# A change to a kernel

A Trainium2 kernel in Tile for eight cores. Each change is traced through the code before it is run; then its result is given, and at the end why.

## The inputs

From the reference program:

~~~python
kernel_name = 'mk_seq_preln_d1_jaxref_r8_61f6dc'
_drawn_inputs = setup_float32
def setup_float32(seed: int=0):
    np.random.seed(seed)
    _w = jnp.asarray
    def _L0_attn_setup():
        import jax, jax.numpy as jnp
        import numpy as np
        N_HEADS = 16
        HEAD_DIM = 64
        ROPE_THETA = 10000.0
        EPS = 1e-06
        def _rmsnorm(x, w):
            rms = jnp.sqrt(jnp.mean(jnp.square(x), axis=-1, keepdims=True) + EPS)
            return x / rms * w
        def _rope(x, cos, sin):
            x1, x2 = jnp.split(x, 2, axis=-1)
            return jnp.concatenate([x1 * cos - x2 * sin, x1 * sin + x2 * cos], axis=-1)
        key = jax.random.key(0)
        ks = jax.random.split(key, 3)
        B, T, C = (2, 256, 128)
        x = jax.random.normal(ks[0], (B, T, C), dtype=jnp.float32)
        wqkv = jax.random.normal(ks[1], (3 * N_HEADS * HEAD_DIM, C), dtype=jnp.float32) * C ** (-0.5)
        wo = jax.random.normal(ks[2], (C, N_HEADS * HEAD_DIM), dtype=jnp.float32) * (N_HEADS * HEAD_DIM) ** (-0.5)
        q_norm_w = jnp.ones((HEAD_DIM,), dtype=jnp.float32)
        k_norm_w = jnp.ones((HEAD_DIM,), dtype=jnp.float32)
        return {'x': x, 'wqkv': wqkv, 'wo': wo, 'q_norm_w': q_norm_w, 'k_norm_w': k_norm_w}
    _L0_attn_in = _L0_attn_setup()
    def _L0_ffn_setup():
        import math
        import jax, jax.numpy as jnp
        import numpy as np
        NUM_EXPERTS = 16
        TOP_K = 2
        CAPACITY_FACTOR = 1.25
        key = jax.random.key(0)
        k1, k2, k3, k4 = jax.random.split(key, 4)
        d, dff, E = (128, 512, NUM_EXPERTS)
        x = jax.random.normal(k1, (4, 256, d), dtype=jnp.float32)
        router_w = jax.random.normal(k2, (E, d), dtype=jnp.float32) * d ** (-0.5)
        router_b = jnp.zeros((E,), dtype=jnp.float32)
        w1 = jax.random.normal(k3, (E, d, dff), dtype=jnp.float32) * 0.02
        b1 = jnp.zeros((E, dff), dtype=jnp.float32)
        w2 = jax.random.normal(k4, (E, dff, d), dtype=jnp.float32) * 0.02
        b2 = jnp.zeros((E, d), dtype=jnp.float32)
        return {'x': x, 'router_w': router_w, 'router_b': router_b, 'w1': w1, 'b1': b1, 'w2': w2, 'b2': b2}
    _L0_ffn_in = _L0_ffn_setup()
    _d = {'L0_attn_x': _L0_attn_in['x'], 'L0_attn_wqkv': _L0_attn_in['wqkv'], 'L0_attn_wo': _L0_attn_in['wo'], 'L0_attn_q_norm_w': _L0_attn_in['q_norm_w'], 'L0_attn_k_norm_w': _L0_attn_in['k_norm_w'], 'L0_ffn_router_w': _L0_ffn_in['router_w'], 'L0_ffn_router_b': _L0_ffn_in['router_b'], 'L0_ffn_w1': _L0_ffn_in['w1'], 'L0_ffn_b1': _L0_ffn_in['b1'], 'L0_ffn_w2': _L0_ffn_in['w2'], 'L0_ffn_b2': _L0_ffn_in['b2']}
    _x0 = _d['L0_attn_x']
    _d['L0_attn_x'] = jax.random.normal(jax.random.fold_in(jax.random.key(0), 1), (8, 512, 128), dtype=_x0.dtype)
    del _x0
    return _d
def setup_float32(seed=0):
    import zlib
    import numpy as np
    out = dict(_drawn_inputs(seed))
    spreads = {'L0_attn_q_norm_w': (1.0, 0.2),
     'L0_attn_k_norm_w': (1.0, 0.2),
     'L0_ffn_router_b': (0.0, 0.294),
     'L0_ffn_b1': (0.0, 0.455),
     'L0_ffn_b2': (0.0, 0.1)}
    factors = {}
    for name, (base, spread) in spreads.items():
        noise = np.random.default_rng([zlib.crc32(name.encode()), seed]).standard_normal(out[name].shape)
        drawn = base * np.exp(spread * noise) if base else spread * noise
        out[name] = jnp.asarray(drawn.astype(out[name].dtype))
    for name, factor in factors.items():
        out[name] = (out[name] * factor).astype(out[name].dtype)
    return out
def setup_inputs():
    return {k: jnp.asarray(v).astype(jnp.bfloat16) for k, v in setup_float32(0).items()}
~~~

## The kernel

This version passes the check below. Parts that the changes do not touch are left out, as marked.

~~~python
import numpy as np
import ml_dtypes
import concourse.bass as bass
import concourse.tile as tile
from concourse import mybir
BF = mybir.dt.bfloat16
F32 = mybir.dt.float32
I32 = mybir.dt.int32
ALU = mybir.AluOpType
ACTF = mybir.ActivationFunctionType
AX = mybir.AxisListType
T, C, H, D, E, F = 512, 128, 16, 64, 16, 512
NT = T // 128
CAP = 640
LIMIT = 60.0
def input_shard_spec():
    return {"L0_attn_x": (("core_a", "core_b", "hbm"), None, None)}
def _consts():
    p = np.arange(128)
    ident = np.eye(128)
    blk = (p[:, None] // 32 == p[None, :] // 32) / 64.0
    tri = (p[None, :] >= p[:, None]).astype(np.float64)
    su = (p[:, None] < p[None, :]).astype(np.float64)
# ... lines 24 to 33 stand in the diff
    qw, kw = ins["L0_attn_q_norm_w"], ins["L0_attn_k_norm_w"]
    rw, rb = ins["L0_ffn_router_w"], ins["L0_ffn_router_b"]
    w1, b1, w2, b2 = ins["L0_ffn_w1"], ins["L0_ffn_b1"], ins["L0_ffn_w2"], ins["L0_ffn_b2"]
# ... lines 37 to 43 stand in the diff
        cp = st.enter_context(tc.sbuf_pool(name="const", bufs=1))
        wks = ExitStack()
        wk = wks.enter_context(tc.sbuf_pool(name="work", bufs=2))
        st.enter_context(tc.manual_schedule(engines={ET.PE, ET.Activation, ET.DVE, ET.Pool}))
        ps = ExitStack()
        ps_s = ps.enter_context(tc.psum_pool(name="ps_s", bufs=2))
        ps_o = ps.enter_context(tc.psum_pool(name="ps_o", bufs=1))
        ps_m = ps.enter_context(tc.psum_pool(name="ps_m", bufs=2))
        V, S, P, X = nc.vector, nc.scalar, nc.gpsimd, nc.tensor
        zt = cp.tile([128, 512], BF, name="zt")
        V.memset(zt[:], 0.0)
        def warm(n):
            pw = ps_m.tile([128, 512], F32, name="m")
            for _ in range(n):
                X.matmul(pw[:], zt[:, 0:128], zt[:], start=True, stop=True)
        warm(8)
        xs = cp.tile([128, NT, C], BF, name="xs")
        nc.sync.dma_start(out=xs[:], in_=x.rearrange("b (p j) c -> p (b j) c", j=NT))
        wrow = cp.tile([4, 32], BF, name="wrow")
        S.dma_start(out=wrow[0:2, :], in_=qw.rearrange("(h i) -> h i", h=2))
        S.dma_start(out=wrow[2:4, :], in_=kw.rearrange("(h i) -> h i", h=2))
        S.preload_act_table_set("natural_log_exp_and_others")
        cb = cp.tile([128, 648], BF, name="cb")
        nc.sync.dma_start(out=cb[:], in_=cb_d[:, 0:648])
        wqk = cp.tile([128, 4, 2, 2, C], BF, name="wqk")
        def load_qk(g):
            for n in range(2):
                for h in range(2):
                    src = wqkv[1024 * n + 256 * g:1024 * n + 256 * g + 256, :].rearrange("(j h i) c -> h j i c", j=4, h=2)[h]
                    nc.sync.dma_start(out=wqk[:, g, n, h, :], in_=src)
        load_qk(0)
        cs = cp.tile([128, 1024], BF, name="cs")
        nc.sync.dma_start(out=cs[:], in_=cb_d[:, 648:648 + 1024])
        wvs = cp.tile([128, 8, C], BF, name="wvs")
        nc.sync.dma_start(out=wvs[:], in_=wqkv[2048:3072, :].rearrange("(n p) c -> p n c", p=128))
        for g in range(1, 4):
            load_qk(g)
        wosb = cp.tile([128, 8, 128], BF, name="wosb")
# ... lines 82 to 89 stand in the diff
        nc.sync.dma_start(out=rbs[:], in_=rb.rearrange("(o e) -> o e", o=1))
        b2sb = cp.tile([16, 128], BF, name="b2sb")
        nc.sync.dma_start(out=b2sb[:], in_=b2[:, :])
        w1sb = cp.tile([128, E, F], BF, name="w1sb")
        w2sb = cp.tile([128, E, 4, C], BF, name="w2sb")
        for q in range(4):
            nc.sync.dma_start(out=w1sb[:, 4 * q:4 * q + 4], in_=w1.rearrange("e d f -> d e f")[:, 4 * q:4 * q + 4])
            nc.sync.dma_start(out=w2sb[:, 4 * q:4 * q + 4], in_=w2.rearrange("e (k p) d -> p e k d", p=128)[:, 4 * q:4 * q + 4])
        ident, blk, tri, su, ones = (cb[:, 128 * i:128 * i + 128] for i in range(5))
        cos, sin = cs[:, 0:512], cs[:, 512:1024]
        pid = nc.gpsimd.partition_id()
        rmask = cp.tile([128, 8], F32, name="rmask")
        nc.gpsimd.dma_start(out=rmask[:], in_=rm_d[bass.ds(pid, 1), :].broadcast_to([128, 8]))
        va = cp.tile([128, NT, H, 65], BF, name="va")
        P.memset(va[:, :, :, 64:65], 1.0)
        st6 = wk.tile([128, NT, 6], F32, name="l1st")
        mv = wk.tile([128, NT, 2], F32, name="l1mv")
        rs = wk.tile([128, NT], F32, name="l1rs")
        for t in range(NT):
            V.bn_stats(out=st6[:, t, :], in_=xs[:, t, :])
        for t in range(NT):
            V.bn_aggr(out=mv[:, t, :], in_=st6[:, t, :])
        S.activation(out=rs[:], in_=mv[:, :, 1], func=ACTF.Ln, bias=1e-5)
        S.activation(out=rs[:], in_=rs[:], func=ACTF.Exp, scale=-0.5)
        wexp = cp.tile([4, 4, 32], BF, name="wexp")
        V.tensor_copy(wexp[:], wrow[:].unsqueeze(1).broadcast_to([4, 4, 32]))
        wf = cp.tile([128, 4], F32, name="wf")
        pr = ps_m.tile([128, 4], F32, name="m")
        X.matmul(pr[:], wexp[:].rearrange("k j i -> k (j i)"), ident[0:4, 0:4], start=True, stop=True)
        xn = cp.tile([128, NT, C], BF, name="xn")
        for t in range(NT):
            (V if t < 3 else P).tensor_scalar(out=xn[:, t, :], in0=xs[:, t, :], scalar1=mv[:, t, 0:1], scalar2=rs[:, t:t + 1], op0=ALU.subtract, op1=ALU.mult)
        S.copy(wf[:], pr[:])
        tab = cp.tile([128, 4, 2, 512], BF, name="tab")
        def table(eng, i):
            tr, hf = ((cos, 0), (sin, 1), (sin, 0), (cos, 1))[i]
            for n in range(2):
                eng.tensor_scalar(out=tab[:, i, n, :], in0=tr, scalar1=wf[:, 2 * n + hf:2 * n + hf + 1], scalar2=0.125 if n == 0 else 1.0, op0=ALU.mult, op1=ALU.mult)
        wqT = cp.tile([128, 4, 2, 2, 128], BF, name="wqT")
        def trans_qk(g, evac):
            pw = ps_m.tile([128, 512], BF, name="m")
            for n in range(4):
                X.transpose(pw[:, 128 * n:128 * n + 128], wqk[:, g, n // 2, n % 2, :], ident)
            evac(wqT[:, g].rearrange("c n h m -> c (n h m)"), pw[:])
        xT = cp.tile([128, T], BF, name="xT")
        pt = ps_m.tile([128, 512], BF, name="m")
        for t in range(NT):
            X.transpose(pt[:, 128 * t:128 * t + 128], xn[:, t, :], ident)
        V.tensor_copy(xT[:].rearrange("c (p j) -> c j p", j=NT), pt[:].rearrange("c (j p) -> c j p", j=NT))
        trans_qk(0, S.copy)
        table(P, 1)
        table(V, 0)
        table(V, 2)
        table(V, 3)
        wvT = cp.tile([128, 1024], BF, name="wvT")
        def trans_v(b, evac):
            pw = ps_m.tile([128, 512], BF, name="m")
            for n in range(4):
                X.transpose(pw[:, 128 * n:128 * n + 128], wvs[:, 4 * b + n, :], ident)
            evac(wvT[:, 512 * b:512 * b + 512], pw[:])
        def v_proj(t, b, evac):
            pv = ps_m.tile([128, 512], F32, name="m")
# ... lines 152 to 158 stand in the diff
            for n in range(4):
                X.transpose(pw[:, 128 * n:128 * n + 128], wosb[:, 4 * b + n, :], ident)
            evac(woT[:, 4 * b:4 * b + 4].rearrange("c n e -> c (n e)"), pw[:])
        def trans_small():
            pr = ps_m.tile([128, 16], BF, name="m")
            X.transpose(pr[:], rwsb[:], ident[0:16, 0:16])
            V.tensor_copy(rwT[:], pr[:])
            pr = ps_m.tile([128, 64], BF, name="m")
            X.transpose(pr[:], b1sb[:], ident[0:64, 0:64])
            V.tensor_copy(b1T[:], pr[:])
        oT = cp.tile([128, 8, T], BF, name="oT")
        RAa = cp.tile([128, 4, 2, 512], BF, name="RAa")
        RBa = cp.tile([128, 4, 2, 512], BF, name="RBa")
        offs = [0, 512, 896, 1152]
        G = [dict() for _ in range(4)]
        def proj(g, hf, evq, evk):
            d = G[g]
            qkx = d["qk%d" % hf] = wk.tile([128, 2, 512], BF, name="qk%d" % hf)
            for n, ev in enumerate((evq, evk)):
                pq = ps_m.tile([128, 512], F32, name="m")
                X.matmul(pq[:], wqT[:, g, n, hf, :], xT[:], start=True, stop=True)
                ev(qkx[:, n, :], pq[:])
        def square(g, hf):
            d = G[g]
            sq = d["sq%d" % hf] = wk.tile([128, 2, 512], BF, name="sq%d" % hf)
            V.tensor_mul(sq[:], d["qk%d" % hf][:], d["qk%d" % hf][:])
        def rope(g):
            d = G[g]
            A, B = d["qk0"], d["qk1"]
            d["t"] = ta, tb, td, te = [wk.tile([128, 2, 512], BF, name=nm) for nm in ("ta", "tb", "td", "te")]
            P.tensor_mul(tb[:], B[:], tab[:, 1])
            V.tensor_mul(ta[:], A[:], tab[:, 0])
            V.tensor_mul(td[:], A[:], tab[:, 2])
            V.tensor_mul(te[:], B[:], tab[:, 3])
        def ssq(g, n):
            d = G[g]
            d["p%d" % n] = pss = ps_m.tile([128, 512], F32, name="m")
            for hf in range(2):
                X.matmul(pss[:], blk, d["sq%d" % hf][:, n, :], start=hf == 0, stop=hf == 1)
        def ln(g, n):
            d = G[g]
            if n == 0:
                d["ln"] = wk.tile([128, 2, 512], F32, name="ln")
            S.activation(out=d["ln"][:, n, :], in_=d["p%d" % n][:], func=ACTF.Ln, bias=1e-6)
        def rstd(g):
            d = G[g]
            d["rr"] = wk.tile([128, 2, 512], BF, name="rr")
            S.activation(out=d["rr"][:], in_=d["ln"][:], func=ACTF.Exp, scale=-0.5)
        def fin_a(g):
            d = G[g]
            ta, tb, td, te = d["t"]
            V.tensor_add(td[:], td[:], te[:])
        def fin_b(g, eng):
            ta, tb, td, te = G[g]["t"]
            eng.tensor_sub(ta[:], ta[:], tb[:])
        def fin_c(g):
            d = G[g]
            ta, tb, td, te = d["t"]
            V.tensor_mul(RBa[:, g], td[:], d["rr"][:])
            V.tensor_mul(RAa[:, g], ta[:], d["rr"][:])
        def scores(g, j):
# ... lines 220 to 223 left out
            w = T - 128 * j
            sp = [ps_s.tile([128, 2, 512], F32, name="s") for _ in range(2)]
            for hf, R in enumerate((RBa, RAa)):
                for h in range(4):
                    b = 32 * h
                    X.matmul(sp[h // 2][:, h % 2, 0:w], R[b:b + 32, g, 1, 128 * j:128 * j + 128], R[b:b + 32, g, 0, 128 * j:T], start=hf == 0, stop=hf == 1, tile_position=(b, 0))
            for hp in range(2):
                S.activation(out=pT[:, 2 * hp:2 * hp + 2, offs[j]:offs[j] + w], in_=sp[hp][:, :, 0:w], func=ACTF.Exp)
        def sel(g, j):
            v = G[g]["pT"][:, :, offs[j]:offs[j] + 128]
            P.affine_select(out=v, in_=v, pattern=[[0, 4], [1, 128]], compare_op=ALU.is_ge, fill=0.0, base=0, channel_multiplier=-1)
        def pv(g, i):
# ... lines 236 to 241 left out
            for h in range(4):
                for j in range(i + 1):
                    o = offs[j] + 128 * (i - j)
                    X.matmul(pov[:, i % 2, h, :], d["pT"][:, h, o:o + 128], va[:, j, 4 * g + h, :], start=j == 0, stop=j == i)
        def norm(g, ip):
# ... lines 247 to 250 left out
            V.tensor_mul(d["ob"][:, 2 * ip:2 * ip + 2], pov[:, :, :, 0:64], rd[:].unsqueeze(3).broadcast_to([128, 2, 4, 64]))
        def pvt(g, ip, last=False):
            d = G[g]
            pt = ps_m.tile([128, 2, 256], BF, name="m")
            for i in range(2):
                for n in range(2):
                    X.transpose(pt[:, n, 128 * i:128 * i + 128], d["ob"][:, 2 * ip + i, 2 * n:2 * n + 2, :].rearrange("p h d -> p (h d)"), ident)
            V.tensor_copy(oT[:, 2 * g:2 * g + 2, 256 * ip:256 * ip + 256], pt[:])
        vc, sc = V.tensor_copy, S.copy
        def proj2(g, hf, pool, nm, evac):
# ... lines 261 to 263 left out
            for n in range(2):
                X.matmul(pq[:, n, :], wqT[:, g, n, hf, :], xT[:], start=True, stop=True)
            evac(qkx[:], pq[:])
        def v_pair(t, b, evac):
            pv = ps_o.tile([128, 2, 512], F32, name="o")
            for u in range(2):
                X.matmul(pv[:, u, :], xT[:, 128 * (t + u):128 * (t + u) + 128], wvT[:, 512 * b:512 * b + 512], start=True, stop=True)
            evac(va[:, t:t + 2, 8 * b:8 * b + 8, 0:64], pv[:].rearrange("p t (h d) -> p t h d", d=64))
        d = G[0]
        proj2(0, 0, ps_s, "s", sc)
        proj2(0, 1, ps_s, "s", vc)
        trans_qk(1, sc)
        square(0, 0)
        d["sq1"] = wk.tile([128, 2, 512], BF, name="sq1")
        S.activation(out=d["sq1"][:], in_=d["qk1"][:], func=ACTF.Square)
        rope(0)
        warm(3)
        trans_v(0, sc)
# ... lines 282 to 289 left out
        proj2(1, 0, ps_o, "o", sc)
        proj(1, 1, sc, sc)
        square(1, 0)
        square(1, 1)
        trans_qk(2, sc)
        warm(6)
        def wo_part(lo, hi, px, stop=False):
            for t in range(NT):
                for n in range(lo, hi):
                    X.matmul(px[:, t, :], oT[:, n, t:T:NT], woT[:, n, :], start=n == 0 and t == 0, stop=stop and t == NT - 1 and n == hi - 1)
        am = cp.tile([4, 1], BF, name="am")
        V.tensor_reduce(out=am[:], in_=wrow[:], op=ALU.max, axis=AX.X, apply_absolute_value=True)
        pam = ps_m.tile([1, 4], F32, name="m")
        X.matmul(pam[:], am[:], ident[0:4, 0:4], start=True, stop=True)
        amx = cp.tile([1, 4], F32, name="amx")
        V.tensor_copy(amx[:], pam[:])
        bq = cp.tile([1, 2], F32, name="bq")
        V.reduce_max(out=bq[:], in_=amx[:].rearrange("o (n h) -> o n h", n=2), axis=AX.X)
        bd2 = cp.tile([1, 1], F32, name="bd2")
        V.tensor_mul(bd2[:], bq[:, 0:1], bq[:, 1:2])
        flag = cp.tile([1, 1], I32, name="flag")
        V.tensor_scalar(out=flag[:], in0=bd2[:], scalar1=LIMIT / 8.0, scalar2=None, op0=ALU.is_gt)
        px = None
        for g in range(4):
            n, m, p = g + 1, g + 2, g - 1
            scores(g, 0)
            if n < 4:
# ... lines 317 to 321 left out
                fin_b(n, P)
# ... lines 323 to 326 left out
                pv(p, 0)
                pv(p, 1)
                norm(p, 0)
            else:
                v_pair(0, 0, sc)
            if g == 3:
                trans_small()
                unsafe = nc.values_load(flag[:], engines=(ET.PE, ET.Activation, ET.DVE, ET.Pool, ET.SP), min_val=0, max_val=1)
            scores(g, 1)
            if n < 4:
                rstd(n)
                fin_a(n)
            sel(g, 1)
            if p >= 0:
                pv(p, 2)
                pv(p, 3)
                if g == 3:
                    norm(p, 1)
                pvt(p, 0)
            else:
                v_pair(2, 0, sc)
            if g == 1:
                trans_qk(3, vc)
            scores(g, 2)
            if m < 4:
                proj(m, 0, sc, vc)
            sel(g, 2)
            if n < 4:
                fin_c(n)
            if m < 4:
                square(m, 0)
            if g == 1:
                trans_v(1, sc)
            if g == 2:
                v_proj(0, 1, sc)
                v_proj(1, 1, vc)
                trans_wo(0, sc)
            if g == 3:
                pvt(p, 1)
                pv(3, 0)
                pv(3, 1)
                norm(3, 0)
                px = ps_m.tile([128, NT, C], F32, name="m")
                wo_part(0, 4, px)
            scores(g, 3)
            sel(g, 3)
            if m < 4:
                proj(m, 1, sc, vc)
                square(m, 1)
            if g == 2:
                v_proj(2, 1, sc)
                v_proj(3, 1, vc)
                trans_wo(1, sc)
            if p >= 0 and g < 3:
                norm(p, 1)
            if g == 3:
                wo_part(4, 6, px)
        pv(3, 2)
        pv(3, 3)
        norm(3, 1)
# ... lines 387 to 393 stand in the diff
        wo_part(6, 8, px, True)
        fks = ExitStack()
        fk = fks.enter_context(tc.sbuf_pool(name="fall", bufs=1))
        with tc.If(unsafe > 0, preferred_fallthrough_block=False):
            fM = fk.tile([128, 896], F32, name="fM")
            P.memset(fM[:], 0.0)
            P.affine_select(out=fM[:], in_=fM[:], pattern=[[-1, 896]], compare_op=ALU.is_ge, fill=-1e30, base=384, channel_multiplier=1)
            with tc.For_i(0, 4, 1) as gi:
                Rg = fk.tile([128, 2, 2, 512], BF, name="fR")
                V.tensor_copy(Rg[:, 0], RAa[:, bass.ds(gi, 1)].rearrange("p g n t -> p (g n) t"))
                V.tensor_copy(Rg[:, 1], RBa[:, bass.ds(gi, 1)].rearrange("p g n t -> p (g n) t"))
                vg = fk.tile([128, NT, 4, 65], BF, name="fv")
                for j in range(NT):
                    V.tensor_copy(vg[:, j], va[:, j, bass.ds(gi * 4, 4), :])
                fob = fk.tile([128, 4, 4, 64], BF, name="ob")
                with tc.For_i(0, 4, 1) as qi:
                    Rq = fk.tile([128, 2, 128], BF, name="fq")
                    V.tensor_copy(Rq[:], Rg[:, :, 0, bass.ds(qi * 128, 128)])
                    for h in range(4):
                        b = 32 * h
                        sp = ps_s.tile([128, 2, 512], F32, name="s")
                        for hf in range(2):
                            X.matmul(sp[:, 0, :], Rq[b:b + 32, hf, :], Rg[b:b + 32, hf, 1, :], start=hf == 0, stop=hf == 1, tile_position=(b, 0))
                        sb = fk.tile([128, 512], F32, name="fs")
                        V.tensor_add(sb[:], sp[:, 0, :], fM[:, bass.ds(384 - qi * 128, 512)])
                        nm = fk.tile([128, 1], F32, name="fm")
                        V.reduce_max(out=nm[:], in_=sb[:], axis=AX.X)
                        V.tensor_scalar(out=nm[:], in0=nm[:], scalar1=-1.0, scalar2=None, op0=ALU.mult)
                        pb_ = fk.tile([128, 512], BF, name="fp")
                        S.activation(out=pb_[:], in_=sb[:], func=ACTF.Exp, bias=nm[:])
                        ptp = ps_o.tile([128, 512], BF, name="o")
                        for j in range(NT):
                            X.transpose(ptp[:, 128 * j:128 * j + 128], pb_[:, 128 * j:128 * j + 128], ident)
                        pts = fk.tile([128, 512], BF, name="ft")
                        V.tensor_copy(pts[:], ptp[:])
                        po = ps_s.tile([128, 2, 512], F32, name="s")
                        for j in range(NT):
                            X.matmul(po[:, 0, 0:65], pts[:, 128 * j:128 * j + 128], vg[:, j, h, :], start=j == 0, stop=j == NT - 1)
                        rd = fk.tile([128, 1], F32, name="frd")
                        V.reciprocal(rd[:], po[:, 0, 64:65])
                        V.tensor_scalar(out=fob[:, bass.ds(qi, 1), h].rearrange("p q d -> p (q d)"), in0=po[:, 0, 0:64], scalar1=rd[:], scalar2=None, op0=ALU.mult)
                for ip in range(2):
                    pt = ps_o.tile([128, 2, 256], BF, name="o")
                    for i in range(2):
                        for n in range(2):
                            X.transpose(pt[:, n, 128 * i:128 * i + 128], fob[:, 2 * ip + i, 2 * n:2 * n + 2, :].rearrange("p h d -> p (h d)"), ident)
                    V.tensor_copy(oT[:, bass.ds(gi * 2, 2), 256 * ip:256 * ip + 256], pt[:])
            wo_part(0, 8, px, True)
        fks.close()
        V.tensor_add(x2[:], px[:], xs[:])
        for t in range(NT):
            V.bn_stats(out=st6[:, t, :], in_=x2[:, t, :])
        for t in range(NT):
            V.bn_aggr(out=mv[:, t, :], in_=st6[:, t, :])
# ... lines 448 to 491 stand in the diff
        for t in range(NT):
# ... lines 493 to 570 stand in the diff
            inc = cc.remote_dma_broadcast_einops(every[:], ob_[:].rearrange("p t c -> p (t c)"), remote_sem=recv, repeat="R p f -> S p R f")
            cc.wait_inc(recv, inc, acquire=[every[:]])
        ov = out.rearrange("b (p j) c -> p b (j c)", j=NT)
        for r in range(2):
            nc.sync.dma_start(out=ov[:, 4 * r:4 * r + 4], in_=every[:, 4 * r:4 * r + 4])
~~~

## The check

Each version is built for the chip and then run in the instruction-level simulator with its race detector on. The run must end, and the outputs must be finite and agree with the reference within bounds. A version can fail by a data race, a semaphore race, a deadlock, NaN or inf, wrong values, a read of memory that it has not written, or a refusal by the build. The simulator fills memory that was never written with NaN and refuses most reads of bytes that still belong to an earlier tile. Tile gives a tile its slot at its first write; tiles of one tag take their slots in the order in which the code first writes them, while other ready work may be reordered; a deadlock over slots is found when the kernel is built.

## Change 1, to the kernel above

~~~diff
--- before.py
+++ after.py
@@ -24,10 +24,16 @@
     ones = np.ones((128, 128))
     ind = (p[:, None] // 32 == np.arange(4)[None, :]) / 64.0
     pad = np.zeros((128, 4))
+    io = np.broadcast_to(1.0 + p[None, :], (128, 128))
     inv = 1.0 / 10000.0 ** (np.arange(0, 64, 2, dtype=np.float32) / 64)
     fr = np.arange(T, dtype=np.float32)[None, :] * inv[p % 32][:, None]
-    allc = np.concatenate([ident, blk, tri, su, ones, ind, pad, np.cos(fr), np.sin(fr)], 1)
+    allc = np.concatenate([ident, blk, tri, su, ones, ind, pad, np.cos(fr), np.sin(fr), io], 1)
     return allc.astype(ml_dtypes.bfloat16)
+ND, NOV = 3, 7
+def _fconsts():
+    p = np.arange(128)
+    thr = np.where(p[:, None] < ND, 1e9, np.array([[128.0, 256.0, 384.0]]))
+    return np.concatenate([thr, np.broadcast_to(np.arange(NOV)[None, :], (128, NOV)), p[:, None]], 1).astype(np.float32)
 def kernel(tc: tile.TileContext, ins: dict, outs: list) -> None:
     nc = tc.nc
     x, wqkv, wo = ins["L0_attn_x"], ins["L0_attn_wqkv"], ins["L0_attn_wo"]
@@ -37,7 +43,7 @@
     out = outs[0]
     cb_d = nc.inline_tensor(_consts(), name="kconst_bf")
     rm_d = nc.inline_tensor(np.tril(np.ones((8, 8), np.float32), -1), name="kconst_rank")
-    idf_d = nc.inline_tensor(np.eye(128, dtype=np.float32), name="kconst_idf")
+    fc_d = nc.inline_tensor(_fconsts(), name="kconst_f32")
     from contextlib import ExitStack
     ET = mybir.EngineType
     with ExitStack() as st:
@@ -82,8 +88,11 @@
         nc.sync.dma_start(out=wosb[:], in_=wo.rearrange("c (n e) -> c n e", e=128))
         b1sb = cp.tile([64, 128], BF, name="b1sb")
         nc.sync.dma_start(out=b1sb[:], in_=b1.rearrange("e (k f) -> (e k) f", f=128))
-        idf = cp.tile([128, 128], F32, name="idf")
-        nc.sync.dma_start(out=idf[:], in_=idf_d[:, :])
+        fc = cp.tile([128, 4 + NOV], F32, name="fc")
+        nc.sync.dma_start(out=fc[:], in_=fc_d[:, :])
+        io = cp.tile([128, 128], BF, name="io")
+        nc.sync.dma_start(out=io[:], in_=cb_d[:, 1672:1800])
+        thr3, i7, icol = fc[:, 0:3], fc[:, 3:3 + NOV], fc[:, 3 + NOV:4 + NOV]
         rwsb = cp.tile([16, C], BF, name="rwsb")
         nc.sync.dma_start(out=rwsb[:], in_=rw[:, :])
         rbs = cp.tile([1, E], BF, name="rbs")
@@ -152,7 +161,7 @@
             X.matmul(pv[:], xT[:, 128 * t:128 * t + 128], wvT[:, 512 * b:512 * b + 512], start=True, stop=True)
             evac(va[:, t, 8 * b:8 * b + 8, 0:64], pv[:].rearrange("p (h d) -> p h d", d=64))
         woT = cp.tile([128, 8, 128], BF, name="woT")
-        rwT = cp.tile([128, 16], F32, name="rwT")
+        rwT = cp.tile([128, 16], BF, name="rwT")
         b1T = cp.tile([128, 64], F32, name="b1T")
         def trans_wo(b, evac):
             pw = ps_m.tile([128, 512], BF, name="m")
@@ -387,7 +396,6 @@
         pvt(3, 0)
         pvt(3, 1)
         x2 = cp.tile([128, NT, C], F32, name="x2")
-        xn2 = cp.tile([128, NT, C], F32, name="xn2")
         st6 = wk.tile([128, NT, 6], F32, name="l2st")
         mv = wk.tile([128, NT, 2], F32, name="l2mv")
         rs = wk.tile([128, NT], F32, name="l2rs")
@@ -448,44 +456,60 @@
         S.activation(out=rs[:], in_=mv[:, :, 1], func=ACTF.Ln, bias=1e-5)
         S.activation(out=rs[:], in_=rs[:], func=ACTF.Exp, scale=-0.5)
         S.preload_act_table_set("gelu_and_others")
-        for t in range(NT):
-            (P if t == 0 else V).tensor_scalar(out=xn2[:, t, :], in0=x2[:, t, :], scalar1=mv[:, t, 0:1], scalar2=rs[:, t:t + 1], op0=ALU.subtract, op1=ALU.mult)
-        x2Tf = cp.tile([128, T], F32, name="x2Tf")
+        warm(7)
+        xc = cp.tile([128, NT, C], F32, name="xc")
+        xh = cp.tile([128, NT, C], BF, name="xh")
+        xl = cp.tile([128, NT, C], BF, name="xl")
+        V.tensor_sub(xc[:], x2[:], mv[:, :, 0:1].broadcast_to([128, NT, C]))
+        rsb = rs[:].unsqueeze(2).broadcast_to([128, NT, C])
+        for u in (0, 2):
+            V.tensor_mul(xh[:, u:u + 2], xc[:, u:u + 2], rsb[:, u:u + 2])
+        P.tensor_mul(xc[:], xc[:], rsb)
         x2T = cp.tile([128, T], BF, name="x2T")
-        pt = ps_m.tile([128, 512], F32, name="m")
-        for t in (1, 2, 3, 0):
-            X.transpose(pt[:, 128 * t:128 * t + 128], xn2[:, t, :], idf[:])
+        pt = ps_m.tile([128, 512], BF, name="m")
+        for t in range(NT):
+            X.transpose(pt[:, 128 * t:128 * t + 128], xh[:, t, :], ident)
         S.copy(x2T[:], pt[:])
-        V.tensor_copy(x2Tf[:], pt[:])
+        V.tensor_sub(xl[:], xc[:], xh[:])
         ps.close()
         wks.close()
         mp = st.enter_context(tc.sbuf_pool(name="moe", bufs=1))
         hp = st.enter_context(tc.sbuf_pool(name="hp", bufs=2))
-        ps_h = st.enter_context(tc.psum_pool(name="ps_h", bufs=4))
-        ps_y = st.enter_context(tc.psum_pool(name="ps_y", bufs=3))
-        ps_r = st.enter_context(tc.psum_pool(name="ps_r", bufs=1))
-        HT = {}
+        ps_h = st.enter_context(tc.psum_pool(name="ps_h", bufs=3))
+        ps_y = st.enter_context(tc.psum_pool(name="ps_y", bufs=2))
+        ps_r = st.enter_context(tc.psum_pool(name="ps_r", bufs=2))
+        ps_c = st.enter_context(tc.psum_pool(name="ps_c", bufs=1))
+        HT, PY = {}, {}
         def up(e, k):
             if k == 0:
                 HT[e] = hp.tile([128, 4, T], BF, name="hT")
             ph = ps_h.tile([128, 512], F32, name="h")
             X.matmul(ph[:], w1sb[:, e, 128 * k:128 * k + 128], x2T[:], start=True, stop=True)
             S.activation(out=HT[e][:, k, :], in_=ph[:], func=ACTF.Gelu, bias=b1T[:, 4 * e + k:4 * e + k + 1])
-        PY = {}
         def down(e, t):
             if t == 0:
                 PY[e] = ps_y.tile([128, NT, C], F32, name="y")
             for k in range(4):
                 X.matmul(PY[e][:, t, :], HT[e][:, k, 128 * t:128 * t + 128], w2sb[:, e, k, :], start=k == 0, stop=k == 3)
+        acc = mp.tile([128, NT, C], F32, name="acc")
+        gt = mp.tile([128, NT, E], F32, name="gt")
         def accum(e):
             for t in range(NT):
-                V.scalar_tensor_tensor(out=acc[:, t, :], in0=PY[e][:, t, :], scalar=gt[:, t, e:e + 1], in1=acc[:, t, :], op0=ALU.mult, op1=ALU.add)
-        for k in range(4):
+                V.scalar_tensor_tensor(out=acc[:, t, :], in0=PY[e][:, t, :], scalar=gt[:, t, e:e + 1], in1=(acc if e else x2)[:, t, :], op0=ALU.mult, op1=ALU.add)
+        for k in range(3):
             up(0, k)
+        xlT = mp.tile([128, T], BF, name="xlT")
+        pt = ps_r.tile([128, 512], BF, name="r")
+        for t in range(NT):
+            X.transpose(pt[:, 128 * t:128 * t + 128], xl[:, t, :], ident)
+        V.tensor_copy(xlT[:], pt[:])
+        up(0, 3)
+        up(1, 0)
         pl = ps_r.tile([128, NT, E], F32, name="r")
         for t in range(NT):
             X.matmul(pl[:, t, :], ones[0:1, :], rbs[:], start=True, stop=False)
-            X.matmul(pl[:, t, :], x2Tf[:, 128 * t:128 * t + 128], rwT[:], start=False, stop=True)
+            X.matmul(pl[:, t, :], x2T[:, 128 * t:128 * t + 128], rwT[:], start=False, stop=False)
+            X.matmul(pl[:, t, :], xlT[:, 128 * t:128 * t + 128], rwT[:], start=False, stop=True)
         lg = mp.tile([128, NT, E], F32, name="lg")
         V.tensor_copy(lg[:], pl[:])
         m8 = mp.tile([128, NT, 8], F32, name="m8")
@@ -493,78 +517,235 @@
             V.max(out=m8[:, t, :], in_=lg[:, t, :])
         mask = mp.tile([128, NT, E], BF, name="mask")
         V.tensor_tensor(out=mask[:], in0=lg[:], in1=m8[:, :, 1:2].broadcast_to([128, NT, E]), op=ALU.is_ge)
+        pre = mp.tile([128, NT + 1, E], BF, name="pre")
+        P.memset(pre[:, 0, :], 0.0)
+        for t in range(NT):
+            V.tensor_add(pre[:, t + 1, :], pre[:, t, :], mask[:, t, :])
+        up(1, 1)
+        down(0, 0)
+        pc = ps_r.tile([128, 2, E], F32, name="r")
+        X.matmul(pc[:, 0, :], su, pre[:, NT, :], start=True, stop=True)
+        X.matmul(pc[:, 1, :], ones, pre[:, NT, :], start=True, stop=True)
+        pos = mp.tile([128, NT, E], F32, name="pos")
+        V.tensor_tensor(out=pos[:], in0=pre[:, 0:NT], in1=pc[:, 0:1, :].broadcast_to([128, NT, E]), op=ALU.add)
+        slot = mp.tile([128, NT, E], BF, name="slot")
+        V.scalar_tensor_tensor(out=slot[:], in0=pos[:], scalar=1.0, in1=mask[:], op0=ALU.add, op1=ALU.mult)
+        SP = mp.tile([128, E, NT, 128], BF, name="SP")
+        def sbuild(e):
+            V.tensor_tensor(out=SP[:, e], in0=io[:].unsqueeze(1).broadcast_to([128, NT, 128]), in1=slot[:, :, e:e + 1].broadcast_to([128, NT, 128]), op=ALU.is_equal)
+        cnt = mp.tile([128, E], F32, name="cnt")
+        V.tensor_copy(cnt[:], pc[:, 1, :])
+        sbuild(ND)
+        sbuild(ND + 1)
+        up(1, 2)
+        down(0, 1)
+        up(1, 3)
+        down(0, 2)
         lsh = mp.tile([128, NT, E], F32, name="lsh")
         ms = mp.tile([128, NT], F32, name="ms")
         V.tensor_add(ms[:], m8[:, :, 0], m8[:, :, 1])
         V.scalar_tensor_tensor(out=lsh[:], in0=ms[:].unsqueeze(2).broadcast_to([128, NT, E]), scalar=-0.5, in1=lg[:], op0=ALU.mult, op1=ALU.add)
-        pos = mp.tile([128, NT, E], F32, name="pos")
-        pm = mp.tile([128, NT, E], F32, name="pm")
-        den = mp.tile([128, NT], F32, name="den")
-        gt = mp.tile([128, NT, E], F32, name="gt")
-        acc = mp.tile([128, NT, C], F32, name="acc")
-        pe_ = mp.tile([128, NT, E], F32, name="pe_")
-        cnt = mp.tile([128, E], F32, name="cnt")
+        th = mp.tile([128, NT, E], F32, name="th")
         call = mp.tile([128, 8, E], F32, name="call")
-        def router_a():
-            S.activation(out=pe_[:], in_=lsh[:], func=ACTF.Tanh)
-            pc = ps_r.tile([128, E], F32, name="r")
+        with tc.collective(replica_groups=[list(range(8))], shared_outs=[call[:]], sems=1) as cc:
+            (recv,) = cc.sems
+            inc = cc.remote_dma_broadcast_einops(call[:], cnt[:], remote_sem=recv, repeat="R p f -> S p R f")
+            cc.wait_inc(recv, inc, acquire=[call[:]])
+        up(2, 0)
+        down(0, 3)
+        S.activation(out=th[:], in_=lsh[:], func=ACTF.Tanh)
+        up(2, 1)
+        down(1, 0)
+        up(2, 2)
+        down(1, 1)
+        up(2, 3)
+        down(1, 2)
+        xg = mp.tile([128, E, 128], BF, name="xg")
+        GT = mp.tile([128, E, T], BF, name="GT")
+        gs = mp.tile([128, E], F32, name="gs")
+        gtb = mp.tile([128, NT, E], BF, name="gtb")
+        HB, YB = {}, {}
+        def gather(lo, hi, evac):
+            pg = ps_r.tile([128, 4, 128], F32, name="r")
             for t in range(NT):
-                X.matmul(pc[:], ones, mask[:, t, :], start=t == 0, stop=t == NT - 1)
-            V.tensor_copy(cnt[:], pc[:])
-            with tc.collective(replica_groups=[list(range(8))], shared_outs=[call[:]], sems=1) as cc:
-                (recv,) = cc.sems
-                inc = cc.remote_dma_broadcast_einops(call[:], cnt[:], remote_sem=recv, repeat="R p f -> S p R f")
-                cc.wait_inc(recv, inc, acquire=[call[:]])
-            pp = ps_r.tile([128, NT, E], F32, name="r")
+                X.matmul(pg[:, 0:hi - lo, :], xh[:, t, :], SP[:, lo:hi, t, :], start=t == 0, stop=t == NT - 1)
+            evac(xg[:, lo:hi], pg[:, 0:hi - lo])
+        def tr(e, evac):
+            pt = ps_r.tile([128, T], BF, name="r")
             for t in range(NT):
-                for u in range(NT):
-                    X.matmul(pp[:, t, :], su, mask[:, u, :], start=u == 0, stop=t == 0 and u == NT - 1)
-                for u in range(t):
-                    X.matmul(pp[:, t, :], ident, mask[:, u, :], start=False, stop=u == t - 1)
-            V.tensor_copy(pos[:], pp[:])
-            V.scalar_tensor_tensor(out=pm[:], in0=pe_[:], scalar=1.0, in1=mask[:], op0=ALU.add, op1=ALU.mult)
+                X.transpose(pt[:, 128 * t:128 * t + 128], SP[:, e, t, :], ident)
+            evac(GT[:, e], pt[:])
+        def slot_gates(lo, hi):
+            pg = ps_r.tile([128, E], F32, name="r")
+            for e in range(lo, hi):
+                for t in range(NT):
+                    X.matmul(pg[:, e:e + 1], SP[:, e, t, :], gtb[:, t, e:e + 1], start=t == 0, stop=t == NT - 1)
+            V.tensor_copy(gs[:, lo:hi], pg[:, lo:hi])
+        def sup(e):
+            ph = ps_h.tile([128, 4, 128], F32, name="h")
+            HB[e] = hp.tile([128, 4, 128], BF, name="hB")
+            for k in range(4):
+                X.matmul(ph[:, k, :], w1sb[:, e, 128 * k:128 * k + 128], xg[:, e, :], start=True, stop=True)
+            for k in range(4):
+                S.activation(out=HB[e][:, k, :], in_=ph[:, k, :], func=ACTF.Gelu, bias=b1T[:, 4 * e + k:4 * e + k + 1])
+        def sdown(e):
+            py = ps_y.tile([128, C], F32, name="y")
+            for k in range(4):
+                X.matmul(py[:], HB[e][:, k, :], w2sb[:, e, k, :], start=k == 0, stop=k == 3)
+            YB[e] = hp.tile([128, C], BF, name="yB")
+            V.tensor_scalar(out=YB[e][:], in0=py[:], scalar1=gs[:, e:e + 1], scalar2=None, op0=ALU.mult)
+        pcm = ps_c.tile([128, NT, C], F32, name="c")
+        def comb(e):
+            for t in range(NT):
+                X.matmul(pcm[:, t, :], GT[:, e, 128 * t:128 * t + 128], YB[e][:], start=False, stop=e == E - 1 and t == NT - 1)
+        def gates():
+            pm = mp.tile([128, NT, E], F32, name="pm")
+            den = mp.tile([128, NT], F32, name="den")
+            V.scalar_tensor_tensor(out=pm[:], in0=th[:], scalar=1.0, in1=mask[:], op0=ALU.add, op1=ALU.mult)
             V.reduce_sum(out=den[:], in_=pm[:], axis=AX.X)
-        def router_b():
             cm = mp.tile([128, 8, E], F32, name="cm")
             V.tensor_mul(cm[:], call[:], rmask[:].unsqueeze(2).broadcast_to([128, 8, E]))
             off = mp.tile([128, E], F32, name="off")
             V.reduce_sum(out=off[:], in_=cm[:].rearrange("p r e -> p e r"), axis=AX.X)
-            V.tensor_add(pos[:], pos[:], off[:].unsqueeze(1).broadcast_to([128, NT, E]))
-            V.scalar_tensor_tensor(out=gt[:], in0=pos[:], scalar=float(CAP), in1=pm[:], op0=ALU.is_lt, op1=ALU.mult)
+            gpos = mp.tile([128, NT, E], F32, name="gpos")
+            V.tensor_add(gpos[:], pos[:], off[:].unsqueeze(1).broadcast_to([128, NT, E]))
+            V.scalar_tensor_tensor(out=gt[:], in0=gpos[:], scalar=float(CAP), in1=pm[:], op0=ALU.is_lt, op1=ALU.mult)
             ks = mp.tile([128, NT], F32, name="ks")
             V.reduce_sum(out=ks[:], in_=gt[:], axis=AX.X)
             V.scalar_tensor_tensor(out=ks[:], in0=den[:], scalar=1e-9, in1=ks[:], op0=ALU.mult, op1=ALU.add)
             V.reciprocal(ks[:], ks[:])
             V.tensor_mul(gt[:], gt[:], ks[:].unsqueeze(2).broadcast_to([128, NT, E]))
-        def router_c():
+            V.tensor_copy(gtb[:], gt[:])
+        def bias2():
             gT = mp.tile([16, T], BF, name="gT")
-            pg = ps_r.tile([16, T], F32, name="r")
+            pg = ps_r.tile([16, T], BF, name="r")
             for t in range(NT):
-                X.transpose(pg[:, 128 * t:128 * t + 128], gt[:, t, :], idf[:])
+                X.transpose(pg[:, 128 * t:128 * t + 128], gtb[:, t, :], ident)
             V.tensor_copy(gT[:], pg[:])
-            pb = ps_r.tile([128, NT, C], F32, name="r")
             for t in range(NT):
-                X.matmul(pb[:, t, :], gT[:, 128 * t:128 * t + 128], b2sb[:], start=True, stop=True)
-            V.tensor_add(acc[:], pb[:], x2[:])
-        for k in range(4):
-            up(1, k)
-        for e in range(E):
-            for t in range(NT):
-                if e and e + 1 < E:
-                    up(e + 1, t)
-                down(e, t)
-            if e == 0:
-                router_a()
-            if e == 2:
-                router_b()
-                router_c()
-                accum(0)
-                accum(1)
-                accum(2)
-            if e > 2:
-                accum(e)
+                X.matmul(pcm[:, t, :], gT[:, 128 * t:128 * t + 128], b2sb[:], start=t == 0, stop=False)
+        eid = mp.tile([1, NOV + 1], I32, name="eid")
+        base = mp.tile([128, NOV], F32, name="base")
+        def overflow_list():
+            po1 = ps_r.tile([16, 1], F32, name="r")
+            X.matmul(po1[:], pre[:, NT, :], ones[:, 0:1], start=True, stop=True)
+            cT = mp.tile([16, 1], F32, name="cT")
+            V.tensor_copy(cT[:], po1[:])
+            n3 = mp.tile([16, 3], F32, name="n3")
+            V.tensor_tensor(out=n3[:], in0=cT[:].broadcast_to([16, 3]), in1=thr3[0:16], op=ALU.is_gt)
+            nov = mp.tile([16, 1], BF, name="nov")
+            with nc.allow_low_precision("counts up to 3"):
+                V.reduce_sum(out=nov[:], in_=n3[:], axis=AX.X)
+            po2 = ps_r.tile([16, 2], F32, name="r")
+            X.matmul(po2[:, 0:1], su[0:16, 0:16], nov[:], start=True, stop=True)
+            X.matmul(po2[:, 1:2], su[0:16, 0:16], nov[:], start=True, stop=False)
+            X.matmul(po2[:, 1:2], ident[0:16, 0:16], nov[:], start=False, stop=True)
+            os_ = mp.tile([16, 2], F32, name="os_")
+            V.tensor_copy(os_[:], po2[:])
+            ge = mp.tile([16, NOV], F32, name="ge")
+            V.tensor_scalar(out=ge[:], in0=i7[0:16], scalar1=os_[:, 0:1], scalar2=None, op0=ALU.is_ge)
+            selT = mp.tile([16, NOV], BF, name="selT")
+            V.scalar_tensor_tensor(out=selT[:], in0=i7[0:16], scalar=os_[:, 1:2], in1=ge[:], op0=ALU.is_lt, op1=ALU.mult)
+            ef = mp.tile([16, 2], BF, name="ef")
+            V.tensor_copy(ef[:, 0:1], icol[0:16])
+            V.tensor_scalar(out=ef[:, 1:2], in0=os_[:, 0:1], scalar1=-1.0, scalar2=1.0, op0=ALU.mult, op1=ALU.add)
+            fb = mp.tile([16, 128], BF, name="fb")
+            V.tensor_copy(fb[:], ef[:, 1:2].broadcast_to([16, 128]))
+            po3 = ps_r.tile([128, 2, 8], F32, name="r")
+            X.matmul(po3[0:1, 0, 0:NOV], ef[:, 0:1], selT[:], start=True, stop=True)
+            X.matmul(po3[0:1, 0, NOV:NOV + 1], ones[0:16, 0:1], nov[:], start=True, stop=True)
+            X.matmul(po3[:, 1, 0:NOV], fb[:], selT[:], start=True, stop=True)
+            V.tensor_copy(eid[:], po3[0:1, 0, :])
+            V.tensor_tensor(out=base[:], in0=po3[:, 1, 0:NOV], in1=i7, op=ALU.add)
+            V.tensor_scalar(out=base[:], in0=base[:], scalar1=128.0, scalar2=None, op0=ALU.mult)
+        vc, sc = V.tensor_copy, S.copy
+        gather(ND, ND + 2, vc)
+        for e in range(ND + 2, ND + 6):
+            sbuild(e)
+        sup(ND)
+        down(1, 3)
+        sup(ND + 1)
+        gather(ND + 2, ND + 6, sc)
+        gates()
+        tr(ND, sc)
+        accum(0)
+        for t in range(NT):
+            down(2, t)
+        bias2()
+        slot_gates(ND, ND + 6)
+        accum(1)
+        accum(2)
+        for i, e in enumerate(range(ND, E)):
+            if e == ND + 2:
+                for u in range(ND + 6, ND + 10):
+                    sbuild(u)
+            if e == ND + 4:
+                gather(ND + 6, ND + 10, vc)
+                slot_gates(ND + 6, ND + 10)
+                for u in range(ND + 10, E):
+                    sbuild(u)
+            if e == ND + 6:
+                gather(ND + 10, E, vc)
+                slot_gates(ND + 10, E)
+                overflow_list()
+                nov_r = nc.values_load(eid[:, NOV:NOV + 1], engines=(ET.PE, ET.Activation, ET.DVE, ET.Pool, ET.SP), min_val=0, max_val=NOV)
+            if e + 1 < E:
+                tr(e + 1, sc if i % 2 else vc)
+            sdown(e)
+            if e + 2 < E:
+                sup(e + 2)
+            if e > ND:
+                comb(e - 1)
+        comb(E - 1)
         ob_ = mp.tile([128, NT, C], BF, name="ob_")
-        V.tensor_copy(ob_[:], acc[:])
+        with tc.If(nov_r > 0, preferred_fallthrough_block=False):
+            with tc.For_i(0, nov_r, 1) as b:
+                ev = nc.values_load(eid[:, bass.ds(b, 1)], engines=(ET.PE, ET.DVE), min_val=0, max_val=E - 1)
+                sl = mp.tile([128, NT], F32, name="sl")
+                V.tensor_copy(sl[:], pos[:, :, bass.ds(ev, 1)].rearrange("p t e -> p (t e)"))
+                mk = mp.tile([128, NT], F32, name="mk")
+                V.tensor_copy(mk[:], mask[:, :, bass.ds(ev, 1)].rearrange("p t e -> p (t e)"))
+                V.scalar_tensor_tensor(out=sl[:], in0=sl[:], scalar=1.0, in1=mk[:], op0=ALU.add, op1=ALU.mult)
+                bs = mp.tile([128, 1], F32, name="bs")
+                V.tensor_copy(bs[:], base[:, bass.ds(b, 1)])
+                V.tensor_scalar(out=sl[:], in0=sl[:], scalar1=bs[:], scalar2=None, op0=ALU.subtract)
+                gc = mp.tile([128, NT], BF, name="gc")
+                V.tensor_copy(gc[:], gt[:, :, bass.ds(ev, 1)].rearrange("p t e -> p (t e)"))
+                bc = mp.tile([128, 4], F32, name="bc")
+                V.tensor_copy(bc[:], b1T[:, bass.ds(ev * 4, 4)])
+                So = mp.tile([128, NT, 128], BF, name="So")
+                for t in range(NT):
+                    V.tensor_scalar(out=So[:, t, :], in0=io[:], scalar1=sl[:, t:t + 1], scalar2=None, op0=ALU.is_equal)
+                pg = ps_r.tile([128, 132], F32, name="r")
+                for t in range(NT):
+                    X.matmul(pg[:, 0:128], xh[:, t, :], So[:, t, :], start=t == 0, stop=t == NT - 1)
+                for t in range(NT):
+                    X.matmul(pg[:, 128:129], So[:, t, :], gc[:, t:t + 1], start=t == 0, stop=t == NT - 1)
+                xo = mp.tile([128, 129], F32, name="xo")
+                V.tensor_copy(xo[:], pg[:, 0:129])
+                xob = mp.tile([128, 128], BF, name="xob")
+                V.tensor_copy(xob[:], xo[:, 0:128])
+                pt = ps_r.tile([128, T], BF, name="r")
+                for t in range(NT):
+                    X.transpose(pt[:, 128 * t:128 * t + 128], So[:, t, :], ident)
+                GTo = mp.tile([128, T], BF, name="GTo")
+                S.copy(GTo[:], pt[:])
+                ph = ps_h.tile([128, 4, 128], F32, name="h")
+                for k in range(4):
+                    X.matmul(ph[:, k, :], w1sb[:, bass.ds(ev, 1), 128 * k:128 * k + 128].rearrange("p e f -> p (e f)"), xob[:], start=True, stop=True)
+                Ho = mp.tile([128, 4, 128], BF, name="Ho")
+                for k in range(4):
+                    S.activation(out=Ho[:, k, :], in_=ph[:, k, :], func=ACTF.Gelu, bias=bc[:, k:k + 1])
+                py = ps_y.tile([128, C], F32, name="y")
+                for k in range(4):
+                    X.matmul(py[:], Ho[:, k, :], w2sb[:, bass.ds(ev, 1), k, :].rearrange("p e c -> p (e c)"), start=k == 0, stop=k == 3)
+                Yo = mp.tile([128, C], BF, name="Yo")
+                V.tensor_scalar(out=Yo[:], in0=py[:], scalar1=xo[:, 128:129], scalar2=None, op0=ALU.mult)
+                pa = ps_h.tile([128, NT, C], F32, name="h")
+                for t in range(NT):
+                    X.matmul(pa[:, t, :], GTo[:, 128 * t:128 * t + 128], Yo[:], start=True, stop=True)
+                V.tensor_add(acc[:], acc[:], pa[:])
+        V.tensor_add(ob_[:], acc[:], pcm[:])
         every = mp.tile([128, 8, NT * C], BF, name="every")
         with tc.collective(replica_groups=[list(range(8))], shared_outs=[every[:]], sems=1) as cc:
             (recv,) = cc.sems
~~~

### Trace

1. Hunks in order.
 - `_consts` appends `io` (128 columns of 1..128); `_fconsts` gives 3 thresholds, 7 indices, one partition column.
 - `idf_d` becomes `fc_d`.
 - Tile `idf` goes; `fc` [128,11] F32 and `io` [128,128] BF arrive by DMA.
 - `rwT` turns BF. `xn2` is dropped.
 - After the second norm: `warm(7)`, `xc`, `xh`, `xl`, BF transposes in `ps_m`.
 - PSUM pools become 3+2+2+1 banks. `accum(0)` reads `x2`. The logits use a hi and a lo product.
 - Router, slots, `SP`, sparse experts 3..15, `pcm`, the overflow list, and an If with a register-bounded loop.

2. Constants. 5*128+4+4 = 648, plus 1024 gives 1672, plus 128 gives 1800; `cb_d[:, 1672:1800]` is exactly `io`. Values 1..128 are exact in bf16. `np.where` on (128,1) and (1,3) gives (128,3); 3+7+1 = 11 = `4 + NOV`. Both tiles are wholly written by DMA before use.

3. Removed names. `idf`, `xn2`, `x2Tf` and `pe_` have no printed reader left. The omitted lines lie in the attention part and are not guessed at.

4. Normalisation. `xc = x2 - mean` on DVE; `xh[:, 0:2]` and `xh[:, 2:4]` read `xc`; then `P.tensor_mul(xc[:], xc[:], rsb)` overwrites it. Can Pool overwrite `xc` before DVE has read it? Tile records that write-after-read on `xc` and makes the wait. `xl = xc - xh` follows the Pool write by the same tracking. Pool's operands are SBUF only. All four `xh` tiles are BF into a BF `pt` with BF `ident`, so dtypes match.

5. `warm(7)` takes an "m" slot while `px` may still be live. Its matmuls need only `zt`; `px` is last read by `V.tensor_add(x2[:], px[:], xs[:])`, earlier in the code, which waits on nothing from `warm`. No cycle.

6. Router numbers. `rwT` is a copy of bf16 data, so BF loses nothing. `x2T` plus `xlT` carries roughly 16 bits of the normalised value, an error near 1e-5 in a logit; the bf16 attention before it is coarser. Each `pl[:, t, :]` group opens with start, then two adds. The later t's start clears the bank's bits, but earlier columns are finished; the Trainium skill says only bits, not data, are cleared.

7. PSUM space. Banks 3+2+2+1 = 8. Largest tiles: `[128,4,128]` F32 and `[128,NT,C]` F32, 2048 bytes each, one bank.
 SBUF: const about 103 KiB, `moe` about 55 KiB (`SP` 16, `GT` 16, `every` 8, `xg` 4, rest small), `hp` 10.5 KiB; near 170 of 208 KiB.

8. Slot of "hT" (2 buffers). `up(2, 0)` stands before `down(0, 3)`, and HT[2] takes HT[0]'s slot. Does this deadlock? The PE matmul of `up(2, 0)` needs only an "h" slot, freed by the Gelu of `up(1, 1)`, earlier on ACT. PE then runs `down(0, 3)`, which needs HT[0] and PY[0]. The ACT Gelu alone waits for it. PE does not wait on that Gelu before `down(0, 3)`. Closed: the wait has no return edge.

9. Slot of "y" (2 buffers). PY[0], PY[1], PY[2], then the `py` tiles. PY[2] needs `accum(0)`, which stands before `down(2, t)` and needs `gates()`, hence `call`. Every core's `cnt` precedes its collective and needs no later work, so all cores arrive. `py` of expert 3 needs `accum(1)`, placed before the loop, fed by `down(1, 3)`. `py` of expert 4 needs `accum(2)`, likewise earlier.

10. Slot of "r" (2 buffers). Order: `xl` transposes (DVE), `pl` (DVE), `pc` (DVE), gather 3..4 (DVE), gather 5..8 (ACT), `tr(3)` (ACT), gate transpose (DVE), slot gates (DVE). Each evacuation stands directly after its writes and depends only on earlier work. The bank for `tr(3)` waits on the DVE copy of gather 3..4, issued before `gates()`.

11. "hB" and "yB". HB[5] is written at e=3 after `sdown(3)` reads HB[3]. YB[5] is written at e=5 after `comb(3)` at e=4. Both are in code order.

12. Data readiness in the expert loop. e=3: `gs` 3..8 from `slot_gates(3, 9)`, `sup(5)` uses gathered 5..8. e=5 builds SP 9..12; e=7 gathers 9..12 before `sup(9)`, then builds 13..15. `tr(9)` at e=8 has SP[9]. e=9 gathers 13..15, `pg[:, 0:3]`; `sup(13)` is at e=11. The last trip e=15 runs `sdown(15)`, `comb(14)`, then `comb(15)`. `GT[:, ND]` is written by `tr(ND, sc)` before the loop, and every later `GT[:, e]` by `tr(e)` in the trip before trip e, so each is written before `comb(e)`. No unwritten read.

13. `pcm`. `bias2` has `start=t == 0`: the first matmul clears the bank's bits, t=1..3 find them clear and overwrite, all `comb` matmuls find them set and add. PE order places `bias2` before every `comb`, and the skill's PSUM page says matmul writes land in issue order. In `slot_gates`, each column's start comes after the previous column's four matmuls are complete groups; data stays.

14. Slot arithmetic. `pre[:, t]` counts prior j in the same partition; `su` sums partitions below; tokens are p*4+j, so `pos` is the local rank. `slot` in BF is exact to 256, and larger values round to at least 256, never into 1..128. Unselected tokens give 0. Empty slots have gate 0 and zero rows in `GT`, so Gelu of the bias contributes nothing. `gpos` is separate, so `pos` stays local.

15. Is `NOV = 7` enough? A core has 1024 assignments; each extra block costs over 128, and 8*129 = 1032 exceeds 1024. So at most 7. `base = (1 - start + i) * 128` gives 128, 256, 384 for an expert's successive blocks, and `sl` minus `base` lands in 1..128 for that block only.

16. `po3`: row 0 columns 0..6 and 7 are written, `eid` copies exactly 8; the second plane is read in 0..6. Each DVE op here has at most one PSUM input. All operands start at partition 0. The bf16 `reduce_sum` of `nov` stands under `allow_low_precision`.

17. The If and loop. `nov_r` is loaded on all five engines; `ev` on PE and DVE, the only engines that index with it (`bc` is copied for ACT). `pos[:, :, bass.ds(ev, 1)].rearrange("p t e -> p (t e)")` merges an inner size-1 dimension; printed passing merges have the size-1 outermost, so this rests on builder behaviour not shown. The merged pattern is step 16, count 4, which is well defined. Ranks may take different trips; both collectives lie outside the loop, so no rank skips one. Loop tiles take slots in `moe`, "r", "h" and "y", all drained by then, while `pcm` keeps its own pool.

18. The sum. `acc` = x2 plus experts 0..2, plus overflow; `pcm` = bias plus experts 3..15. `V.tensor_add(ob_[:], acc[:], pcm[:])` joins them with one PSUM operand. Every expert is counted once.

19. Weighing. No certain fault was found. The riskiest new access is the start-False accumulation into `pcm`, closed by `start=t == 0` in `bias2`, issued before the first `comb`. What is left is the builder's view of step 17 and the slot crossing of step 8. The forecast is a pass.

Verdict before the run: it passes the check (chance of passing: 80 in 100).

### Result

The version passed the check.

## Why change 1 passed

A near version deadlocked:

~~~text
concourse.bass_interp.DeadlockException: Deadlock detected!
Tile y_1408 (needed by I-1409, InstMatmult from kernel.py::493) is waiting for a slot of tag 'y' (without tag= or offset=, a tile's tag is its name) of pool 'ps_y' (bufs=2); all of that tag's slots are held by y_1294, y_1348.
If the tiles on a line above must be live at the same time, raise bufs= for their tag or give some of them another tag.
Core 0, ins I-1410, InstMatmult from kernel.py::493 deadlocked waiting for instruction I-1409, InstMatmult from kernel.py::493 to start in instruction I-1410
[cut]
~~~

From that version to this one (the hunks that bear on the fault; 3 others are left out):

~~~diff
--- before.py
+++ after.py
@@ -666,15 +666,14 @@
         down(1, 3)
         sup(ND + 1)
-        down(2, 0)
-        down(2, 1)
-        down(2, 2)
-        down(2, 3)
+        gather(ND + 2, ND + 6, sc)
         gates()
-        gather(ND + 2, ND + 6, sc)
+        tr(ND, sc)
+        accum(0)
+        for t in range(NT):
+            down(2, t)
         bias2()
         slot_gates(ND, ND + 6)
-        tr(ND, sc)
-        for e in range(3):
-            accum(e)
+        accum(1)
+        accum(2)
         for i, e in enumerate(range(ND, E)):
             if e == ND + 2:
~~~

The easiest place to break was the two-buffer tag "y" in `ps_y`. `down(0, ...)` and `down(1, ...)` fill both slots with PY[0] and PY[1]; PY[2], first written by `down(2, 0)`, needs PY[0] released, and `accum(0)` is the only reader of PY[0].

In the near version, `down(2, 0)` to `down(2, 3)` stood before `gates()`, and all three `accum(e)` came after `bias2()`, `slot_gates` and `tr(ND, sc)`. With PE, ACT, DVE and Pool under `tc.manual_schedule`, PE sat at the matmul of `down(2, 0)`. `accum(0)` needs `gt` and follows on DVE the copies in `bias2` and `slot_gates`, which wait for PE matmuls queued behind that blocked one. The message fits: a "y" tile waits while two hold all slots, and the next matmul waits for it. The message names line 493, which in this version is the matmul of `down`; `down` runs only for experts 0 to 2, in that order, so the three tiles are PY[2], PY[0] and PY[1], provided the omitted hunks do not move that line.

Now `accum(0)` stands directly after `gates()` and `tr(ND, sc)`, ahead of `down(2, t)`. Everything it needs is issued on PE earlier. `accum(1)` and `accum(2)` then free slots before `sdown(ND)` and `sdown(ND + 1)`.

The rule, from the message and the code: on manually scheduled engines, the first write of a tile beyond `bufs` must not stand, in queue order, ahead of the last read of the tile it replaces or of anything that this read waits for.

On a chip. No chip run of this version is shown, and a pass in the simulator leaves that open.

The trace in hindsight. The forecast was right. Step 9 decided it: PY[2] needs `accum(0)`, which "stands before `down(2, t)`".

Step 14 holds: an empty slot has both a gate of 0 and a zero row in `GT`.

Step 15 is false in its figure: 8*129 charges one extra assignment to every block, though an expert with several extra blocks needs only one assignment beyond 128 times their number.

Recounted, eight extra blocks need 8*128 = 1024 assignments and one more for each overflowing expert; an expert has at most three extra blocks, so at least three experts overflow, and 1027 exceeds 1024. The conclusion that 7 suffices stands. Step 17 rested on unshown builder behaviour for the inner-dimension merge; the build accepting it settles that. Step 7's SBUF total was an estimate; the pass settles that it fits. Whether the If arm ran is not shown.

To carry over. When a change reorders work on manually scheduled engines, take each tag with few buffers and check that neither the last read of the tile being replaced, nor any of its inputs, nor anything queued ahead of these on their engines, waits for work queued behind the first write of the tile that needs its slot.
